# A change to a kernel

A Trainium2 kernel in raw Bass. Each change is traced through the code before it is run; then its result is given, and at the end why.

## The inputs

The reference program's inputs, by name, type and shape:

~~~text
x: float32 [3125, 128]
src: int32 [53125]
dst: int32 [53125]
edge_type_8: int32 [53125]
L0_gnn_W1: float32 [8, 128, 128]
L0_gnn_root1: float32 [128, 128]
L0_gnn_b1: float32 [128]
L0_gnn_W2: float32 [8, 128, 128]
L0_gnn_root2: float32 [128, 128]
L0_gnn_b2: float32 [128]
L0_gnn_W3: float32 [8, 128, 128]
L0_gnn_root3: float32 [128, 128]
L0_gnn_b3: float32 [128]
L1_gnn_W1: float32 [128, 128]
L1_gnn_b1: float32 [128]
L1_gnn_W2: float32 [128, 128]
L1_gnn_b2: float32 [128]
L1_gnn_gamma: float32 [128]
L1_gnn_beta: float32 [128]
~~~

## The kernel

This version passes the check below. Parts that the changes do not touch are left out, as marked.

~~~python
from contextlib import ExitStack
import concourse.bass as bass
from concourse import mybir
ALU = mybir.AluOpType
ACT = mybir.ActivationFunctionType
F32 = mybir.dt.float32
BF16 = mybir.dt.bfloat16
I32 = mybir.dt.int32
I16 = mybir.dt.int16
U8 = mybir.dt.uint8
AXIS_X = mybir.AxisListType.X
ds = bass.ds
P = 128
REL = 8
PARTS = 3
LAYERS = 4
GIN = LAYERS - 1
LAST_REL = GIN - 1
LN_EPS = 1e-5
BN_EPS = 1e-5
LAG = 2
# ... lines 22 to 26 left out
EARLY = 32
HALO = 64
SLOTS = 32
BATCH = 8
SELS = 32
CHUNK = 16
STAGES = 3
# ... lines 34 to 36 left out
BANKS = 2
H_BANKS = 3
A_BANKS = 3
REACH = 12
HOTS = 6
# ... lines 42 to 46 left out
WIDE = 512
XR_RING = 8
FILLS = 4
REGS = 16
FORE = 48
FORE_RING = 12
FORE_PACE = 2
# ... lines 54 to 59 stand in the diff
    tiles, blocks = cdiv(edges, P), cdiv(nodes, P)
    per_block = cdiv(edges, nodes)
    assert (blocks - 1) * per_block < tiles <= blocks * per_block
    assert tiles % CHUNK == 0 and edges == per_block * nodes
    assert all(sum(groups) == blocks for groups in SUM_BLOCKS)
    return tiles, blocks, per_block
def gnn_kernel(nc, x, src_t, dst_t, type_t, limits, w_rel, root_w, bias_w,
               gin_w1, gin_b1, gin_w2, gin_b2, gamma, beta, out, tables, recip_rows, EDGES):
    N, D = x.shape
    TILES, BLOCKS, DEG = plan(N, EDGES)
    LAST = BLOCKS - 1
    FULL = LAST * P
    ND_LAST = N - FULL
    NP = BLOCKS * P
    COLS = TILES + 1
    PAD_NODE = N + 5
    CHUNKS = TILES // CHUNK
    CHUNK_KEYS = CHUNK * P
    GROUPS = cdiv(BLOCKS, 4)
    assert REL * (PAD_NODE + 1) < 2 ** 15
    start_of = [P * (t - t % BATCH) // DEG - LEAD + STEP * (t % BATCH) for t in range(TILES)]
    FORE_STEP = start_of[BATCH] - start_of[0]
    fore_start = [FORE_STEP * (t // BATCH) + STEP * (t % BATCH) - FORE_LEAD for t in range(FORE)]
    FORE_SLACK = max(P * t // DEG - FORE_LEAD - s for t, s in enumerate(fore_start))
    assert all(P * t // DEG - FORE_LEAD >= s for t, s in enumerate(fore_start))
    FORE_LOW, FORE_HIGH = -DEG * FORE_LEAD, DEG * (FORE_SPAN - 1 - FORE_LEAD - FORE_SLACK) - (DEG - 1)
    SLACK = max(P * t // DEG - LEAD - start_of[t] for t in range(TILES))
    LOW, HIGH = -DEG * LEAD, DEG * (SPAN - 1 - LEAD - SLACK) - (DEG - 1)
# ... lines 88 to 91 left out
    def pieces(L, t):
        s, found = start_of[t], []
        for k, (b0, b1) in enumerate(span_of[L]):
# ... lines 95 to 102 left out
    assert all(pieces(L, last[L][k])[0][0] == k and len(pieces(L, last[L][k])) == 2
               for L in range(LAYERS) for k in range(SUMS[L] - 1))
    assert TILES % BATCH == 0 and TILES % REGS == 0 and all(last[L][SUMS[L] - 1] == TILES - 1 for L in range(LAYERS))
# ... lines 106 to 110 left out
    FULL_OUT = H_BANKS + A_BANKS
    TAIL_OUT = N - WIDE * FULL_OUT
    assert len(CHUNKS_OUT) == FULL_OUT + 1 and NA % 4 == 0
    dense_at, after = {}, 0
    for b in range(BLOCKS):
        for part in range(PARTS):
# ... lines 117 to 120 left out
    assert FORE % BATCH == 0
    def key_pieces(t):
        s, found = fore_start[t], []
        for j in range(KEY_BANKS):
            lo, hi = max(s, KEY_BANK * j), min(s + FORE_SPAN, KEY_BANK * (j + 1))
            if lo < hi:
                found.append((j, REL * (lo - KEY_BANK * j), REL * (lo - s), REL * (hi - lo)))
        return found
    KEY_BANKS = cdiv(fore_start[FORE - 1] + FORE_SPAN, KEY_BANK)
    key_tiles = [[t for t in range(FORE) if any(p[0] == j for p in key_pieces(t))] for j in range(KEY_BANKS)]
    assert KEY_BANK * KEY_BANKS <= P * SUM_BLOCKS[0][0] and FORE < first[0][1]
    head_order = [("fore", t) for t in range(FORE_RING)]
    for t in range(FORE_RING, FORE, FORE_PACE):
        head_order += [("tile", FORE + (t - FORE_RING) // FORE_PACE)] + [("fore", f) for f in range(t, t + FORE_PACE)]
    HEAD = FORE + (FORE - FORE_RING) // FORE_PACE
    for j in range(0, KEY_BANKS, 2):
        at = head_order.index(("fore", key_tiles[min(j + 1, KEY_BANKS - 1)][-1])) + 3
        head_order.insert(min(at, len(head_order)), ("banks", j))
# ... lines 139 to 144 stand in the diff
        def sb(name, shape, dt=F32):
            return ctx.enter_context(nc.sbuf_tensor(name, shape, dt))
        def sem(name):
            return ctx.enter_context(nc.semaphore(name))
        x_rows = sb("x_rows", [P, BLOCKS, D])
        xT = sb("xT", [P, NP])
        rows = sb("rows", [P, SLOTS, D])
        sel = sb("sel", [P, SELS, SPAN])
        sel_all = sel[:].rearrange("p a k -> p (a k)")
        w_all = sb("w_all", [P, GIN, REL + 1, D])
        w_gin = sb("w_gin", [P, 2, D])
        vecs = sb("vecs", [P, 8])
        stage = sb("stage", [P, STAGES, REL * D])
        iota = sb("iota", [P, EARLY + NP])
        idx = sb("idx", [P, COLS], I32)
        key_f = sb("key_f", [P, COLS])
        norm = sb("norm", [P, COLS])
        code_lo = sb("code_lo", [P, 2 * TILES])
        code, lo_f = code_lo[:, 0:TILES], code_lo[:, TILES:2 * TILES]
        wide = sb("wide", [P, 4 * P])
        ident = wide[:, 0:P]
        zeros = wide[:, P:3 * P].bitcast(BF16)
        ones = sb("ones", [P, P])
        halo = sb("halo", [1, HALO], I16)
        flag = sb("flag", [P, 2], I32)
        small = sb("small", [P, 8])
        ln_stat = sb("ln_stat", [P, BLOCKS, 6])
        ln_mv = sb("ln_mv", [P, BLOCKS, 2])
        ln_sd = sb("ln_sd", [P, BLOCKS])
        ln_rs = sb("ln_rs", [P, BLOCKS])
        ln_nm = sb("ln_nm", [P, BLOCKS])
        bn = sb("bn", [P, max(SUMS), 6])
        agg_s = sb("agg_s", [P, 2, 4 * P])
        hid = sb("hid", [P, 2, 4 * P])
        key_sums = hid
        count = sb("count", [P, 2, BATCH])
        col_i = sb("col_i", [P, 1], I32)
        rest = sb("rest", [P, 4 * P])
        OWN = 448
        early = sb("early", [P, OWN + BLOCKS * NA // 4])
        adjacency = early[:, OWN:OWN + BLOCKS * NA // 4].bitcast(U8).rearrange("p (b d) -> p b d", d=NA)
        clear = early[:, OWN:OWN + BLOCKS * NA // 4]
        dst_f = early[:, OWN - COLS:OWN]
# ... lines 188 to 191 left out
        dst_i = shared(COLS).bitcast(I32)
        src_i = shared(COLS).bitcast(I32)
        type_i = shared(COLS).bitcast(I32)
        tile_at = shared(COLS).bitcast(I32)
        hi_i = shared(COLS).bitcast(I32)
        xr_rows = shared(BLOCKS * D).rearrange("p (b f) -> p b f", f=D)
        iota_i = shared(EARLY + NP).bitcast(I32)
        all_sums = shared(NP)
        fore_rows = shared(FORE * D).rearrange("p (a f) -> p a f", f=D)
        fore_at = rest[:, 0:FORE].bitcast(I32)
        key_near = rest[:, FORE:2 * FORE]
        shift = rest[:, 2 * FORE:2 * FORE + 3 * P]
        assert taken[-1] <= OWN + BLOCKS * NA // 4
        xn0 = xr_rows
        KEYS = REL * FORE_SPAN
        fore_sel = early[:, taken[6]:taken[6] + FORE_RING * KEYS].rearrange("p (a k) -> p a k", k=KEYS)
        assert taken[7] - taken[6] == EARLY + NP and taken[8] - taken[6] >= FORE_RING * KEYS
        y_rows = xr_rows
        scratch = sb("scratch", [P, BLOCKS * PARTS * D // 2])
        chunks = scratch[:, 0:CHUNK_KEYS + 2 * HALO].bitcast(I16).rearrange("p (a k) -> p a k", a=2)
        HOT = BLOCKS * REACH
        hot = scratch[:, 0:HOTS * HOT // 2].bitcast(BF16).rearrange("p (a k) -> p a k", a=HOTS)
        low = scratch[:, HOTS * HOT // 2:HOTS * (HOT + P) // 2].bitcast(BF16).rearrange("p (a k) -> p a k", a=HOTS)
# ... lines 215 to 220 stand in the diff
        SPARE = FULL_OUT * WIDE
        spare = w_all[:].rearrange("p l r o -> p (l r o)").bitcast(BF16)
        in_stage = stage[:].rearrange("p a k -> p (a k)").bitcast(BF16)
        fills = [room[:, SPARE * n:SPARE * n + SPARE] for room in (in_stage, spare) for n in range(2)]
        assert 2 * SPARE <= 2 * D * ((GIN - 1) * (REL + 1) + REL)
# ... lines 226 to 232 stand in the diff
        y_turn = sel_all[:, 0:2 * 512].rearrange("p (a k) -> p a k", k=512)
        found = rows_flat[:, 0:CHUNK_KEYS]
        def bank(name):
            return ctx.enter_context(nc.psum_tensor(name, [P, 512], F32))
        ps_agg = [bank(f"ps_agg{n}") for n in range(BANKS)]
        ps_h = [bank(f"ps_h{n}") for n in range(H_BANKS)]
        ps_a = [bank(f"ps_a{n}") for n in range(A_BANKS)]
        ps_out = ps_h + ps_a + [ps_agg[(SUMS_TO[GIN] - 2) % BANKS]]
        ps_keys, ps_total, ps_base = ps_a[1], ps_a[0], ps_a[2]
        ps_after, ps_far = ps_a[0], ps_a[1]
# ... lines 243 to 272 left out
        s_fill = sem("s_fill")
# ... lines 274 to 291 left out
        s_xturn = sem("s_xturn")
        s_xT = sem("s_xT")
        s_row = [sem(f"s_row{n}") for n in range(SLOTS)]
        s_sel = sem("s_sel")
# ... lines 296 to 301 stand in the diff
        s_key_bank = sem("s_key_bank")
        s_key_used = sem("s_key_used")
        s_mm = sem("s_mm")
        s_sums = sem("s_sums")
# ... lines 306 to 308 left out
        s_evA = sem("s_evA")
        s_evD = sem("s_evD")
        s_stage = [sem(f"s_stage{n}") for n in range(STAGES)]
# ... lines 312 to 336 left out
        def nodes_of(b):
            return P if b < LAST else ND_LAST
        def wait_sums(eng, L, k, fast):
            if fast and k == SUMS[L] - 1:
                eng.wait_ge(s_mm, (TILES * (L + 1) - FORE) // BATCH)
# ... lines 342 to 345 left out
        def wait_bank(eng, L, k):
# ... lines 347 to 349 left out
            elif SUMS_TO[LAST_REL] <= earlier < SUMS_TO[GIN]:
# ... lines 351 to 353 left out
        def sums_of(L, k):
            return ps_agg[(SUMS_TO[L] + k) % BANKS][:, 0:P * SUM_BLOCKS[L][k]]
# ... lines 356 to 359 left out
        def table_of(L, b):
            return BLOCKS * L + b
        def block_of(b):
            return slice(P * b, P * b + P)
        def turn_x(pe, g):
# ... lines 365 to 368 left out
            for b in range(b0, b1):
                mm = nc.tensor.transpose(ps_agg[g % 2][:, P * (b - b0):P * (b - b0) + P], xn0[:, b, :], ident[:])
            mm.then_inc(s_xturn, 1)
        def transform(pe, L, b, half):
            if half == 0:
# ... lines 374 to 376 left out
                elif b == span_of[L - 1][sums_with[L - 1][b]][0]:
                    if b == 0 and L == 1:
                        pe.wait_ge(s_wr, 16 * (GIN - 1))
                    pe.wait_ge(s_close, SUMS_TO[L - 1] + sums_with[L - 1][b] + 1)
            earlier = 2 * table_of(L, b) + half - H_BANKS
            if earlier >= 0:
                pe.wait_ge((s_evA, s_evD)[earlier % 2], earlier // 2 + 1)
# ... lines 384 to 386 left out
        def open_sums(pe, L, k):
            wait_bank(pe, L, k)
            psum = sums_of(L, k)
            if L < GIN:
                nc.tensor.matmul(psum, w_all[:, L, REL, :], xT[:, nodes_in(L, k)], start=True, stop=False)
# ... lines 392 to 398 left out
        def sum_tile(pe, L, t):
            G = TILES * L + t
            if G % BATCH == 0:
                pe.wait_ge(s_sel, (G - FORE) // BATCH + 1)
            pe.wait_ge(s_row[G % SLOTS], 16 * ((G - FORE) // SLOTS + 1))
            for k, at, in_window, width in pieces(L, t):
                if t == first[L][k]:
                    open_sums(pe, L, k)
                mm = nc.tensor.matmul(sums_of(L, k)[:, at:at + width], rows[:, G % SLOTS, :],
                                      sel[:, G % SELS, in_window:in_window + width], start=False,
                                      stop=(t == last[L][k]))
                if t == last[L][k] and k < SUMS[L] - 1:
                    mm.then_inc(s_sums, 1)
            if t % BATCH == BATCH - 1:
                mm.then_inc(s_mm, 1)
        def fore_tile(pe, t):
            for j, at, in_window, width in key_pieces(t):
                if t == key_tiles[j][0]:
                    if j >= A_BANKS:
                        pe.wait_ge(s_key_bank, j - A_BANKS + 1)
                    nc.tensor.matmul(ps_a[j % A_BANKS][:], zeros[:, 0:P], zeros[:], start=True, stop=False)
            pe.wait_ge(s_fore_sel, t + 1)
            pe.wait_ge(s_fore_row[t // BATCH], 16 * BATCH)
            for j, at, in_window, width in key_pieces(t):
                mm = nc.tensor.matmul(ps_a[j % A_BANKS][:, at:at + width], fore_rows[:, t, :],
                                      fore_sel[:, t % FORE_RING, in_window:in_window + width], start=False,
                                      stop=(t == key_tiles[j][-1]))
            mm.then_inc(s_fore, 1)
        def key_banks(pe, j):
            banks = min(2, KEY_BANKS - j)
            pe.wait_ge(s_key_bank, j + banks)
            by_relation = key_sums[:, 0:banks, :].rearrange("p a (n r) -> p (a n) r", r=REL)
            for r in range(REL):
# ... lines 432 to 437 stand in the diff
                mm = nc.tensor.transpose(sums_of(LAST_REL, k)[:, P * n:P * n + P], hid[:, k % 2, P * n:P * n + P], ident[:])
            mm.then_inc(s_hturn, 1)
        def pairs(pe, a):
            pe.wait_ge(s_low, a + 1)
# ... lines 442 to 444 left out
            nc.tensor.matmul(ps_a[a % A_BANKS][:, 0:HOT], low[:, a % HOTS, :], hot[:, a % HOTS, :],
# ... lines 446 to 453 left out
        def dense(pe, b, part):
            wait_dense(pe, b, part)
            if b == 0 and part == 0:
                pe.wait_ge(s_evA, BLOCKS * GIN)
                pe.wait_ge(s_evD, BLOCKS * GIN)
                pe.wait_ge(s_add, TILES)
            for q in range(FULL_OUT):
                mm = nc.tensor.matmul(ps_out[q][:], xp[:, b, part, :], fill_of(b)[:, WIDE * q:WIDE * q + WIDE],
                                      start=(b == 0 and part == 0), stop=False)
            if part == PARTS - 1:
                mm.then_inc(s_dense, 1)
        def dense_tail(pe, b):
# ... lines 466 to 469 left out
            for part in range(PARTS):
                mm = nc.tensor.matmul(ps_out[FULL_OUT][:, 0:TAIL_OUT], xp[:, b, part, :], fill_tail[:, b, :],
                                      start=(b == 0 and part == 0), stop=(b == LAST and part == PARTS - 1))
            if b == LAST:
                mm.then_inc(s_out, 1)
        def dense_last(pe, q):
            for part in range(PARTS):
                if q == 0:
                    wait_dense(pe, LAST, part)
                mm = nc.tensor.matmul(ps_out[q][:], xp[:, LAST, part, :], fill_of(LAST)[:, WIDE * q:WIDE * q + WIDE],
                                      start=False, stop=(part == PARTS - 1))
            mm.then_inc(s_out, 1)
# ... lines 482 to 491 left out
        def gin_first(pe, k):
            pe.wait_ge(s_close, SUMS_TO[GIN] + k + 1)
# ... lines 494 to 509 left out
        def scalar_xT(act, g):
            b0, b1 = x_groups[g]
            act.wait_ge(s_xturn, g + 1)
            nc.scalar.copy(xT[:, P * b0:P * b1], ps_agg[g % 2][:, 0:P * (b1 - b0)]).then_inc(s_xT, 1)
        def scalar_norm(act, g):
            b0, b1 = x_groups[g]
            act.wait_ge(s_nm0, g + 1)
            for b in range(b0, b1):
                done = nc.scalar.activation(xn0[:, b, :], x_rows[:, b, :], ACT.Relu, bias=ln_nm[:, b:b + 1],
                                            scale=ln_rs[:, b:b + 1])
            done.then_inc(s_xn, 1)
        def key_whole(act, j):
# ... lines 522 to 524 left out
            nc.scalar.copy(key_sums[:, j % 2, :], ps_a[j % A_BANKS][:]).then_inc(s_key_bank, 1)
        def evacuate(eng, copy, L, b, half):
            H = table_of(L, b)
            eng.wait_ge(s_h, 2 * H + half + 1)
            if H >= STAGES:
                eng.wait_ge(s_stage[H % STAGES], 32 * (H // STAGES))
            copy(stage[:, H % STAGES, 512 * half:512 * half + 512], half_bank(L, b, half)[:]
                 ).then_inc((s_evA, s_evD)[half], 1)
        def close_rel(act, L, k, fast):
            wait_sums(act, L, k, fast)
            nc.scalar.activation(xT[:, nodes_in(L, k)], sums_of(L, k), ACT.Relu,
                                 bias=vecs[:, L:L + 1]).then_inc(s_close, 1)
        def close_hid(act, k, fast):
# ... lines 538 to 540 left out
            nc.scalar.activation(hid[:, k % 2, 0:P * SUM_BLOCKS[LAST_REL][k]], sums_of(LAST_REL, k), ACT.Relu,
# ... lines 542 to 546 left out
        def close_ln(act, k, fast):
# ... lines 548 to 551 left out
            for b in range(b0, b1):
                mine = xr_ring[:, b % XR_RING, :] if fast else xr_rows[:, b, :]
                done = nc.scalar.activation(mine, x_rows[:, b, :], ACT.Relu, bias=ln_nm[:, b:b + 1],
                                            scale=ln_rs[:, b:b + 1])
            done.then_inc(s_xr, 1)
# ... lines 557 to 559 left out
        def rest_of(k):
            b0, b1 = span_of[LAST_REL][k]
            return rest[:, 0:D * (b1 - b0)].rearrange("p (b f) -> p b f", f=D)
# ... lines 563 to 565 left out
        def part0(act, k):
            act.wait_ge(s_xr, k + 1)
            nc.scalar.copy(part_of(k, 0), ring_of(k)).then_inc(s_p0, 1)
        def part1(act, k):
            act.wait_ge(s_r1, k + 1)
            nc.scalar.copy(part_of(k, 1), rest_of(k)).then_inc(s_p1, 1)
        def fill(act, b):
            if b == 0:
                act.wait_ge(s_add, TILES)
                for n in range(STAGES):
                    act.wait_ge(s_stage[n], 32 * len([H for H in range(BLOCKS * GIN) if H % STAGES == n]))
            if b >= FILLS:
                act.wait_ge(s_dense, b - FILLS + 1)
            nc.scalar.copy(fill_of(b), adjacency[:, b, 0:SPARE]).then_inc(s_fill, 1)
        def fill_rest(act):
            nc.scalar.copy(fill_tail, adjacency[:, :, SPARE:N]).then_inc(s_tail, 1)
        def close_agg(act, k, fast):
            wait_sums(act, GIN, k, fast)
            if k >= 2:
                act.wait_ge(s_w1, k - 1)
            nc.scalar.copy(agg_s[:, k % 2, 0:P * SUM_BLOCKS[GIN][k]], sums_of(GIN, k)).then_inc(s_close, 1)
        def close_gin(act, k):
            W = P * SUM_BLOCKS[GIN][k]
# ... lines 589 to 591 left out
            nc.scalar.activation(xT[:, nodes_in(GIN, k)], ps_h[1][:, 0:W], ACT.Identity,
                                 bias=vecs[:, 4:5]).then_inc(s_z, 1)
        def hots(act, a):
# ... lines 595 to 599 left out
            if a >= HOTS:
                act.wait_ge(s_step, a - HOTS + 1)
            nc.scalar.activation(hot[:, a % HOTS, :], apart[:, a % 2, :], ACT.Relu, bias=ones[:, 0:1], scale=-1.0
                                 ).then_inc(s_hot, 1)
        def away(act, a):
            if a >= 2:
                act.wait_ge(s_hot, a - 1)
            nc.scalar.activation(apart[:, a % 2, :], iota[:, EARLY:EARLY + HOT], ACT.Abs, bias=code[:, a:a + 1]
# ... lines 608 to 620 left out
        def scalar_layer(act, L, fast, behind_first=None):
            for k in range(SUMS[L]):
                if k == 1 and behind_first:
                    behind_first()
                if L < LAST_REL:
                    close_rel(act, L, k, fast)
                    for b in range(*span_of[L][k]):
                        evacuate(act, nc.scalar.copy, L + 1, b, 0)
                elif L == LAST_REL:
                    close_hid(act, k, fast)
                    close_sd(act, k)
                    close_ln(act, k, fast)
                else:
                    close_agg(act, k, fast)
                    close_gin(act, k)
        def stats_x(dve, g):
            b0, b1 = x_groups[g]
            dve.wait_ge(s_x[g], 16)
            for b in range(b0, b1):
                done = nc.vector.bn_stats(ln_stat[:, b, :], x_rows[:, b, :])
            done.then_inc(s_stat, 1)
            dve.wait_ge(s_stat, g + 1)
            for b in range(b0, b1):
                done = nc.vector.bn_aggr(ln_mv[:, b, :], ln_stat[:, b, :])
            done.then_inc(s_mv, 1)
        def norm_x(dve, g):
# ... lines 647 to 650 left out
            nc.vector.scalar_tensor_tensor(ln_nm[:, b0:b1], ln_mv[:, b0:b1, 0], -1.0, ln_rs[:, b0:b1],
                                           ALU.mult, ALU.mult).then_inc(s_nm0, 1)
        def fore_select(dve, t):
            if t % BATCH == 0:
                dve.wait_ge(s_norm, t // BATCH + 1)
            if t >= FORE_RING:
# ... lines 657 to 662 stand in the diff
                dve.wait_ge(s_chunk[c % 2], 16 * (c // 2 + 1))
            done = nc.vector.tensor_scalar(match[:, t % BATCH, :], chunks[:, c % 2, at:at + 2 * P], key_f[:, t:t + 1],
                                           0.0, ALU.is_equal, ALU.add, accum_out=count[:, t // BATCH % 2, t % BATCH:t % BATCH + 1])
            if t % BATCH == BATCH - 1:
                done.then_inc(s_match, 1)
        def norm_batch(dve, g):
            dve.wait_ge(s_match, g + 1)
            nc.vector.reciprocal(norm[:, BATCH * g:BATCH * g + BATCH], count[:, g % 2, :]).then_inc(s_norm, 1)
        def select(dve, L, t):
            G = TILES * L + t
            if t % BATCH == 0:
                if G >= FORE + SELS:
                    dve.wait_ge(s_mm, (G - FORE - SELS) // BATCH + 1)
                if L == 0:
                    dve.wait_ge(s_norm, t // BATCH + 1)
# ... lines 678 to 684 stand in the diff
                done.then_inc(s_sel, 1)
        def close_residual(dve, k):
            b0, b1 = span_of[LAST_REL][k]
            dve.wait_ge(s_hturn, k + 1)
            nc.vector.tensor_tensor(x_rows[:, b0:b1, :].rearrange("p b f -> p (b f)"),
                                    sums_of(LAST_REL, k),
                                    x_rows[:, b0:b1, :].rearrange("p b f -> p (b f)"), ALU.add).then_inc(s_x1, 1)
            dve.wait_ge(s_x1, k + 1)
            for b in range(b0, b1):
                done = nc.vector.bn_stats(ln_stat[:, b, :], x_rows[:, b, :])
            done.then_inc(s_stat, 1)
            dve.wait_ge(s_stat, GROUPS + k + 1)
            for b in range(b0, b1):
                done = nc.vector.bn_aggr(ln_mv[:, b, :], ln_stat[:, b, :])
            done.then_inc(s_mv, 1)
        def close_rstd(dve, k):
# ... lines 701 to 704 left out
            nc.vector.scalar_tensor_tensor(ln_nm[:, b0:b1], ln_mv[:, b0:b1, 0], -1.0, ln_rs[:, b0:b1],
                                           ALU.mult, ALU.mult).then_inc(s_nm, 1)
# ... lines 707 to 719 left out
        def close_stats(dve, k):
            b0, b1 = span_of[GIN][k]
            dve.wait_ge(s_z, k + 1)
            nc.vector.bn_stats(bn[:, k, :], xT[:, P * b0:P * (b1 - 1) + nodes_of(b1 - 1)]).then_inc(s_bn, 1)
        def code_block(dve):
            nc.vector.tensor_scalar(hi_i, src_i, 7, None, ALU.arith_shift_right).then_inc(s_code, 1)
        def code_low(dve):
            dve.wait_ge(s_code, 1)
            nc.vector.scalar_tensor_tensor(lo_f, hi_i[:, 0:TILES], -float(P), src_i[:, 0:TILES], ALU.mult, ALU.add
                                           ).then_inc(s_code, 1)
        def code_whole(dve):
            nc.vector.scalar_tensor_tensor(code, hi_i[:, 0:TILES], -float(REACH), code, ALU.mult, ALU.subtract
                                           ).then_inc(s_code, 1)
        def code_pads(dve):
# ... lines 734 to 743 left out
        def lows(dve, a):
            if a >= HOTS:
                dve.wait_ge(s_step, a - HOTS + 1)
            nc.vector.tensor_scalar(low[:, a % HOTS, :], iota[:, EARLY:EARLY + P], lo_f[:, a:a + 1], None, ALU.is_equal
                                    ).then_inc(s_low, 1)
        def add(dve, a, node):
# ... lines 750 to 754 left out
            mine = adjacency[:, :, ds(node, REACH)]
# ... lines 756 to 767 left out
        def store_rows(sp, L, b):
            H = table_of(L, b)
            rows_out = h_tables[L][REL * P * b:REL * P * (b + 1), :].rearrange("(p r) o -> p r o", r=REL)
            rows_in = stage[:, H % STAGES, :].rearrange("p (r o) -> p r o", o=D)
            sp.wait_ge(s_evA, H + 1)
            sp.dma_start(rows_out[:, 0:4, :], rows_in[:, 0:4, :]).then_inc(s_stage[H % STAGES], 16)
            sp.wait_ge(s_evD, H + 1)
            sp.dma_start(rows_out[:, 4:8, :], rows_in[:, 4:8, :]).then_inc(s_stage[H % STAGES], 16)
# ... lines 776 to 780 left out
        def load_chunk(sp, c):
            sp.dma_start(chunks[:, c % 2, :], key_rows[0:1, CHUNK_KEYS * c:CHUNK_KEYS * (c + 1) + 2 * HALO].broadcast_to(
                [P, CHUNK_KEYS + 2 * HALO])).then_inc(s_chunk[c % 2], 16)
        def wait_table(pool, L):
            if L == GIN:
                pool.wait_ge(s_xr_out, 16 * SUMS[LAST_REL])
                return
            for n in range(STAGES):
                pool.wait_ge(s_stage[n], 32 * len([H for H in range(BLOCKS * (L + 1)) if H % STAGES == n]))
# ... lines 790 to 796 left out
        def _(sp):
# ... lines 798 to 811 left out
            sp.dma_start(w_all[:, 0, 0:REL, :], w_rel[0].rearrange("r f o -> f r o")).then_inc(s_w0, 16)
# ... lines 813 to 818 left out
            sp.dma_start(key_rows[0:1, HALO + whole * P * P:HALO + COLS * P].rearrange("o (p k) -> (o p) k", k=P),
                         key_turn[0:COLS - whole * P, whole, :]).then_inc(s_key_out, 16)
            sp.dma_start(key_rows[0:1, 0:HALO], halo[:]).then_inc(s_key_out, 16)
# ... lines 822 to 837 left out
            def load_w():
                for L in range(1, GIN):
                    sp.dma_start(w_all[:, L, 0:REL, :], w_rel[L].rearrange("r f o -> f r o")).then_inc(s_wr, 16)
# ... lines 841 to 859 left out
            with sp.Else():
# ... lines 861 to 866 left out
                for L in range(1, GIN):
# ... lines 868 to 871 left out
            for q in range(GROUPS):
                b0, b1 = x_groups[q]
                n = nodes_of(b1 - 1)
# ... lines 875 to 879 left out
        def _(pool):
# ... lines 881 to 886 left out
            nc.gpsimd.iota(tile_at[:], pattern=[[P, COLS]], base=0, channel_multiplier=0).then_inc(s_pool_const, 1)
            nc.gpsimd.iota(fore_at, pattern=[[REL * FORE_STEP, FORE // BATCH], [REL * STEP, BATCH]], base=-REL * FORE_LEAD,
                           channel_multiplier=0).then_inc(s_pool_const, 1)
            nc.gpsimd.iota(iota_i, pattern=[[1, EARLY + NP]], base=-EARLY, channel_multiplier=0).then_inc(s_pool_const, 1)
            pool.wait_ge(s_src, 32)
            pool.wait_ge(s_x0, 16 * GROUPS)
            for t in range(FORE):
                pool.indirect_dma_start(fore_rows[:, t, :], None, x0_table,
                                        bass.IndirectOffsetOnAxis(ap=src_i[:, t:t + 1], axis=0)
# ... lines 896 to 898 left out
            fast = pool.value_load(flag[0:1, 0:1], min_val=0, max_val=1)
            def gather(L, slot, column, landed):
                table = h_tables[L] if L < GIN else xr_table
                pool.indirect_dma_start(rows[:, slot, :], None, table,
# ... lines 903 to 914 stand in the diff
                    wait_table(pool, L)
                    with pool.Fori(0, TILES) as t:
                        pool.wait_ge(g_idx, TILES * L + t + 1)
                        pool.sem_inc(g_asked, 1)
                        gather(L, 0, col_i[:], g_row)
        @block.scalar
        def _(act):
            act.dma_start(dst_i, dst_t[:, 0:COLS]).then_inc(s_edges, 16)
            act.dma_start(type_i[:], type_t[:, 0:COLS]).then_inc(s_src, 16)
            act.dma_start(src_i[:], src_t[:, 0:COLS]).then_inc(s_src, 16)
# ... lines 925 to 927 left out
            whole = COLS // P
# ... lines 929 to 933 left out
            nc.scalar.copy(key_turn[:, 0:whole, :], ps_keys[:, 0:whole * P].rearrange("p (q k) -> p q k", k=P)
                           ).then_inc(s_key_copy, 1)
            nc.scalar.copy(key_turn[0:COLS - whole * P, whole, :],
                           ps_keys[0:COLS - whole * P, whole * P:whole * P + P]).then_inc(s_key_copy, 1)
            scalar_xT(act, 0)
            for g in range(GROUPS):
                if g + 1 < GROUPS:
                    scalar_xT(act, g + 1)
                for b in range(*x_groups[g]):
                    evacuate(act, nc.scalar.copy, 0, b, 0)
                    evacuate(act, nc.scalar.copy, 0, b, 1)
                if g == 2:
                    act.wait_ge(s_pool_const, 5)
                    nc.scalar.copy(iota[:], iota_i).then_inc(s_iota, 1)
            act.wait_ge(s_w, 16 * (GIN + GIN + 2 + 4))
            act.wait_ge(s_flag, 1)
            fast = act.value_load(flag[0:1, 0:1], min_val=0, max_val=1)
            with act.If(fast != 0):
                for j in range(KEY_BANKS):
                    key_whole(act, j)
                def clear_adjacency():
                    act.wait_ge(s_key_out, 48)
# ... lines 956 to 961 stand in the diff
                    act.wait_ge(s_clear, BLOCKS)
                    own = adjacency[:, 0, 0:P]
# ... lines 964 to 970 stand in the diff
                        hots(act, t)
                    for k in range(SUMS[1]):
                        if last[1][k] + 1 == t:
                            close_rel(act, 1, k, True)
                    for b in range(BLOCKS):
                        if turn_of(1, b, 0) + 1 == t:
                            evacuate(act, nc.scalar.copy, 2, b, 0)
# ... lines 978 to 982 left out
                for b in range(BLOCKS):
                    todo.append((0 if b < FILLS else dense_at[b - FILLS, PARTS - 1] + 1, b, fill, (b,)))
                todo.append((1, 0, fill_rest, ()))
                for when, n, work, given in sorted(todo, key=lambda item: item[:2]):
                    work(act, *given)
# ... lines 988 to 993 left out
            with act.Else():
                act.wait_ge(s_x0, 16 * GROUPS)
                for L in range(LAYERS):
                    index = idx if L < GIN else src_i
                    with act.Fori(0, TILES) as t:
                        act.wait_ge(g_mm, BLOCKS * TILES * L + BLOCKS * t + 1)
                        nc.scalar.copy(col_i[:], index[:, ds(t, 1)]).then_inc(g_idx, 1)
# ... lines 1001 to 1011 left out
        def _(dve):
# ... lines 1013 to 1022 left out
            nc.vector.tensor_scalar(dst_pad, dst_i, 0.0, float(PAD_NODE + 1), ALU.is_lt, ALU.mult
# ... lines 1024 to 1030 left out
            nc.vector.scalar_tensor_tensor(key_f[:], dst_f, float(REL), type_i[:], ALU.mult, ALU.add
# ... lines 1032 to 1036 left out
            dst, after, far = dst_f[:, 0:TILES], ps_after[:, 0:TILES], ps_far[:, 0:TILES]
            dve.wait_ge(s_pool_const, 3)
            nc.vector.scalar_tensor_tensor(dev, dst, float(DEG), tile_at[:, 0:TILES], ALU.mult, ALU.subtract
                                           ).then_inc(s_broke, 1)
            dve.wait_ge(s_base, 1)
            nc.vector.tensor_tensor(code, dst, ps_base[:, 0:TILES], ALU.subtract).then_inc(s_diff, 1)
            dve.wait_ge(s_shifted, 1)
            nc.vector.tensor_tensor(broke[:, 0, :], after, dst, ALU.is_lt)
            dve.wait_ge(s_diff, 1)
            nc.vector.tensor_scalar(broke[:, 4, :], code, float(REACH - 1), None, ALU.is_gt).then_inc(s_diff, 1)
# ... lines 1047 to 1052 stand in the diff
            nc.vector.tensor_tensor(broke[:, 1, :], far, dst, ALU.is_le).then_inc(s_broke, 1)
            dve.wait_ge(s_diff, 2)
            nc.vector.scalar_tensor_tensor(broke[:, 4, :], dst, float(N), broke[:, 4, :], ALU.is_lt, ALU.mult)
            dve.wait_ge(s_broke, 2)
            nc.vector.scalar_tensor_tensor(broke[:, 1, :], dst, float(N), broke[:, 1, :], ALU.is_lt, ALU.mult
                                           ).then_inc(s_broke, 1)
            dve.wait_ge(s_broke, 3)
            nc.vector.reduce_sum(small[:, 0:1], all_broke, AXIS_X).then_inc(s_metric, 1)
            nc.vector.scalar_tensor_tensor(idx[:], src_i[:], float(REL), type_i[:], ALU.mult, ALU.add
                                           ).then_inc(s_idx, 1)
            dve.wait_ge(s_pool_const, 4)
            nc.vector.tensor_tensor(key_near, key_f[:, 0:FORE], fore_at, ALU.subtract).then_inc(s_near, 1)
            dve.wait_ge(s_total, 1)
            nc.vector.tensor_scalar(flag[:, 0:1], ps_total[:, 0:1], 0.0, None, ALU.is_equal).then_inc(s_flag, 1)
            dve.wait_ge(s_flag, 1)
            fast = dve.value_load(flag[0:1, 0:1], min_val=0, max_val=1)
            with dve.If(fast != 0):
# ... lines 1070 to 1078 left out
                match_to(min(CHUNK * 2, FORE + BATCH))
# ... lines 1080 to 1083 left out
                match_to(FORE + BATCH)
                for t in range(FORE, HEAD + SELS - BATCH, BATCH):
# ... lines 1086 to 1088 left out
                    for f in range(FORE_RING + FORE_PACE * (t - FORE), min(FORE_RING + FORE_PACE * (t - FORE + BATCH), FORE)):
                        fore_select(dve, f)
                    done_to = t + BATCH
                AHEAD = SELS - BATCH
                for s in range(done_to, turn_of(0, LAST, 1) + AHEAD + 1):
# ... lines 1094 to 1102 stand in the diff
                dve.wait_ge(s_match, TILES // BATCH)
                nc.vector.tensor_copy(base_i[0:1, :], dst_f[0:1, 0:TILES]).then_inc(s_base_i, 1)
                dve.wait_ge(s_base_i, 1)
                AHEAD = ADD_BEHIND - A_BEHIND
# ... lines 1107 to 1132 left out
                for s in range(TILES):
                    select(dve, L, s)
                    while todo and todo[0][0] <= s:
                        when, n, work, given = todo.pop(0)
                        work(dve, *given)
                for when, n, work, given in todo:
                    work(dve, *given)
# ... lines 1140 to 1147 left out
            with dve.Else():
                dve.wait_ge(s_iota, 1)
                nc.vector.memset(norm[:], 0.0).then_inc(g_found, 1)
                for c in range(CHUNKS):
                    dve.wait_ge(s_chunk[c % 2], 16 * (c // 2 + 1))
                    with dve.Fori(0, TILES) as t:
                        step = 3 * TILES * c + 3 * t
                        dve.wait_ge(g_found, step + 1)
                        nc.vector.tensor_scalar(found, chunks[:, c % 2, HALO:HALO + CHUNK_KEYS], key_f[:, ds(t, 1)],
                                                None, ALU.is_equal).then_inc(g_found, 1)
# ... lines 1158 to 1163 left out
                nc.vector.tensor_scalar(norm[:], norm[:], 1.0, None, ALU.max).then_inc(g_count, 1)
                dve.wait_ge(g_count, 1)
                nc.vector.reciprocal(norm[:], norm[:]).then_inc(g_count, 1)
                dve.wait_ge(g_count, 2)
                dve.sem_inc(g_add, 1)
                for L in range(LAYERS):
# ... lines 1170 to 1173 left out
                    with dve.Fori(0, TILES) as t:
                        for b in range(BLOCKS):
                            step = BLOCKS * TILES * L + BLOCKS * t + b
                            dst = dst_f[:, ds(t, 1)]
                            if L < GIN:
                                nc.vector.tensor_scalar(sel_all[:, 0:P], iota[:, EARLY + P * b:EARLY + P * b + P], dst, norm[:, ds(t, 1)],
                                                        ALU.is_equal, ALU.mult).then_inc(g_sel, 1)
                            else:
                                nc.vector.tensor_scalar(sel_all[:, 0:P], iota[:, EARLY + P * b:EARLY + P * b + P], dst, None,
                                                        ALU.is_equal).then_inc(g_sel, 1)
                            dve.wait_ge(g_mm, step + 2)
                            dve.wait_ge(g_add, step + 1)
                            nc.vector.tensor_tensor(all_sums[:, block_of(b)], all_sums[:, block_of(b)],
                                                    ps_a[0][:, 0:P], ALU.add).then_inc(g_add, 1)
# ... lines 1188 to 1197 left out
                dve.wait_ge(s_bn, SUMS[GIN])
                nc.vector.bn_aggr(small[:, 1:3], bn[:, 0:SUMS[GIN], :].rearrange("p b s -> p (b s)")).then_inc(s_fin, 1)
# ... lines 1200 to 1202 left out
            nc.vector.tensor_tensor(small[:, 5:6], small[:, 4:5], vecs[:, 5:6], ALU.mult).then_inc(s_fin, 1)
            dve.wait_ge(s_fin, 3)
            nc.vector.tensor_tensor(small[:, 7:8], small[:, 1:2], small[:, 5:6], ALU.mult).then_inc(s_fin, 1)
# ... lines 1206 to 1208 left out
            for q in range(GROUPS):
                b0, b1 = x_groups[q]
                dve.wait_ge(s_yturn, q + 1)
                nc.vector.tensor_tensor(y_rows[:, b0:b1, :].rearrange("p b f -> p (b f)"),
                                        ps_agg[q % BANKS][:, 0:D * (b1 - b0)],
                                        x_rows[:, b0:b1, :].rearrange("p b f -> p (b f)"), ALU.add).then_inc(s_yout, 1)
        @block.tensor
        def _(pe):
# ... lines 1217 to 1219 left out
            for q in range(cdiv(COLS, P)):
                n = min(P, COLS - P * q)
                mm = nc.tensor.transpose(ps_keys[0:n, P * q:P * q + P], key_f[:, P * q:P * q + n], ident[:])
            mm.then_inc(s_key_turn, 1)
# ... lines 1224 to 1234 left out
            shifted(ps_far, HALO)
# ... lines 1236 to 1248 left out
            pe.wait_ge(s_w, 16 * (GIN + GIN + 2 + 4))
# ... lines 1250 to 1252 left out
            with pe.If(fast != 0):
# ... lines 1254 to 1257 left out
                    elif what == "tile":
                        sum_tile(pe, 0, n)
                    else:
                        key_banks(pe, n)
# ... lines 1262 to 1267 stand in the diff
                            for half in range(2):
                                if turn_of(L, b, half) == t:
                                    transform(pe, L + 1, b, half)
# ... lines 1271 to 1273 left out
                                transform(pe, L + 1, b, half)
                for a in range(TILES - A_BEHIND, TILES):
                    pairs(pe, a)
# ... lines 1277 to 1282 stand in the diff
                    for b in range(LAST):
                        for part in range(PARTS):
                            if dense_at[b, part] == t:
                                dense(pe, b, part)
# ... lines 1287 to 1291 left out
                for b in range(LAST):
                    for part in range(PARTS):
# ... lines 1294 to 1306 left out
            with pe.Else():
                pe.sem_inc(g_mm, 1)
                for L in range(LAYERS):
                    with pe.Fori(0, TILES) as t:
                        pe.wait_ge(g_row, 16 * TILES * L + 16 * t + 16)
                        for b in range(BLOCKS):
# ... lines 1313 to 1315 left out
                            nc.tensor.matmul(ps_a[0][:, 0:P], rows[:, 0, :], sel_all[:, 0:P], start=True, stop=True
                                             ).then_inc(g_mm, 1)
                    pe.wait_ge(g_add, BLOCKS * TILES * (L + 1) + 1)
                    for k in range(SUMS[L]):
                        open_sums(pe, L, k)
                        nc.tensor.matmul(sums_of(L, k), ident[:], all_sums[:, nodes_in(L, k)], start=False,
# ... lines 1322 to 1331 left out
            for q in range(GROUPS):
# ... lines 1333 to 1336 left out
                for b in range(b0, b1):
                    at = P * (b - b0)
                    mm = nc.tensor.transpose(ps_agg[q % BANKS][:, at:at + P], y_turn[:, q % 2, at:at + P], ident[:])
                mm.then_inc(s_yturn, 1)
def kernel(x, src, dst, edge_type_8, L0_gnn_W1, L0_gnn_root1, L0_gnn_b1, L0_gnn_W2, L0_gnn_root2, L0_gnn_b2,
# ... lines 1342 to 1346 left out
    N, D = x.shape
# ... lines 1348 to 1354 left out
    j, late = t // per_block, t % per_block >= LAG
# ... lines 1356 to 1379 left out
~~~

## The check

Each version is built for the chip and then run in the instruction-level simulator with its race detector on. The run must end, and the outputs must be finite and agree with the reference within bounds. A version can fail by a data race, a semaphore race, a deadlock, NaN or inf, wrong values, a read of memory that it has not written, or a refusal by the build. The simulator fills memory that was never written with NaN and refuses most reads of bytes that still belong to an earlier tile.

## Change 1, to the kernel above

~~~diff
--- before.py
+++ after.py
@@ -54,6 +54,10 @@
 FORE_SPAN = 48
 FORE_LEAD = 18
 KEY_BANK = 64
+LATE_TILES = 7
+LATE_BLOCKS = 2
+LATE_AT = 96
+LATE_SUM = 10
 def cdiv(a, b):
     return -(-a // b)
 def plan(nodes, edges):
@@ -139,6 +143,10 @@
     assert HEAD < last[0][0] and HEAD - FORE < SELS
     key_rows = nc.dram_tensor("key_rows", (1, HALO + COLS * P), I16, kind="Internal").ap()
     h_tables = [nc.dram_tensor(f"h_table{l}", (NP * REL, D), F32, kind="Internal").ap() for l in range(GIN)]
+    NOT_LATE = P * (BLOCKS - LATE_BLOCKS)
+    late_blocks = range(BLOCKS - LATE_BLOCKS, BLOCKS)
+    LATE_KEYS = REL * KEY_BANK
+    assert LATE_TILES < BATCH and 2 * LATE_BLOCKS >= 2 and P * LATE_TILES < DEG * KEY_BANK
     x0_table = nc.dram_tensor("x0_table", (NP, D), F32, kind="Internal").ap()
     xr_table = nc.dram_tensor("xr_table", (NP, D), F32, kind="Internal").ap()
     with ExitStack() as ctx:
@@ -215,6 +223,15 @@
         apart = scratch[:, HOTS * (HOT + P) // 2:HOTS * (HOT + P) // 2 + 2 * HOT].rearrange("p (a k) -> p a k", a=2)
         xp = scratch[:].bitcast(BF16).rearrange("p (b a f) -> p b a f", a=PARTS, f=D)
         base_i = key_f[:, 0:TILES].bitcast(I32)
+        late = sb("late", [P, 3, LATE_TILES])
+        late_idx, late_norm, late_src = late[:, 0, :].bitcast(I32), late[:, 1, :], late[:, 2, :]
+        room = CHUNK_KEYS + 2 * HALO
+        late_edges = scratch[:, room:room + LATE_BLOCKS * LATE_KEYS].rearrange("p (a k) -> p a k", k=LATE_KEYS)
+        room += LATE_BLOCKS * LATE_KEYS
+        late_from = scratch[:, room:room + 2 * LATE_BLOCKS * P].rearrange("p (a k) -> p a k", a=2)
+        room += 2 * LATE_BLOCKS * P
+        late_to = scratch[:, room:room + 2 * LATE_KEYS].rearrange("p (a k) -> p a k", a=2)
+        assert room + 2 * LATE_KEYS <= BLOCKS * PARTS * D // 2 and HOTS * (HOT + P) // 2 + 2 * HOT <= CHUNK_KEYS + 2 * HALO
         key_turn = agg_s[:, 0, 0:2 * P].bitcast(I16).rearrange("p (q k) -> p q k", k=P)
         match = agg_s[:].rearrange("p a k -> p (a k)").bitcast(BF16).rearrange("p (a k) -> p a k", a=BATCH)
         xr_ring = agg_s[:].rearrange("p a (b f) -> p (a b) f", f=D)
@@ -226,7 +243,8 @@
         fill_tail = code_lo[:].bitcast(BF16)[:, 0:BLOCKS * TAIL_OUT].rearrange("p (b d) -> p b d", d=TAIL_OUT)
         rows_flat = rows[:].rearrange("p a k -> p (a k)")
         dst_pad = rows_flat[:, 0:COLS]
-        all_broke = rows_flat[:, COLS:COLS + 5 * TILES + 2 * FORE]
+        all_broke = rows_flat[:, COLS:COLS + 5 * TILES + 2 * FORE + LATE_TILES]
+        late_broke = all_broke[:, 5 * TILES + 2 * FORE:]
         broke = all_broke[:, 0:5 * TILES].rearrange("p (a t) -> p a t", t=TILES)
         fore_broke = all_broke[:, 5 * TILES:5 * TILES + 2 * FORE].rearrange("p (a t) -> p a t", t=FORE)
         dev = norm[:, 0:TILES]
@@ -296,6 +314,9 @@
         s_nm0 = sem("s_nm0")
         s_x0 = sem("s_x0")
         s_near = sem("s_near")
+        s_late_made = sem("s_late_made")
+        s_late_used = sem("s_late_used")
+        s_late_edges = sem("s_late_edges")
         s_fore_sel = sem("s_fore_sel")
         s_fore = sem("s_fore")
         s_fore_row = [sem(f"s_fore_row{n}") for n in range(FORE // BATCH)]
@@ -432,6 +453,22 @@
                 mm = nc.tensor.matmul(sums_of(0, 0)[:, KEY_BANK * j:KEY_BANK * (j + banks)], w_all[:, 0, r, :],
                                       by_relation[:, :, r], start=False, stop=False)
             mm.then_inc(s_key_used, 1)
+        def late_pairs(pe, t):
+            pe.wait_ge(s_late_made, t + 2)
+            for n in range(LATE_BLOCKS):
+                mm = nc.tensor.matmul(ps_a[n][:], late_from[:, t % 2, P * n:P * n + P], late_to[:, t % 2, :],
+                                      start=(t == 0), stop=(t == LATE_TILES - 1))
+            mm.then_inc(s_late_used, 1)
+        def late_sums(pe, L):
+            pe.wait_ge(s_evA, BLOCKS * (L + 1))
+            pe.wait_ge(s_evD, BLOCKS * (L + 1))
+            pe.wait_ge(s_late_edges, LATE_BLOCKS)
+            for n, b in enumerate(late_blocks):
+                count, slot = nodes_of(b), table_of(L, b) % STAGES
+                by_relation = late_edges[0:count, n, :].rearrange("p (n r) -> p n r", r=REL)
+                for r in range(REL):
+                    nc.tensor.matmul(sums_of(L, 0)[:, 0:KEY_BANK], stage[0:count, slot, D * r:D * r + D],
+                                     by_relation[:, :, r], start=False, stop=False)
         def turn_back(pe, k):
             pe.wait_ge(s_close, SUMS_TO[LAST_REL] + k + 1)
             for n in range(SUM_BLOCKS[LAST_REL][k]):
@@ -657,6 +694,19 @@
                 dve.wait_ge(s_fore, t - FORE_RING + 1)
             nc.vector.tensor_scalar(fore_sel[:, t % FORE_RING, :], iota[:, EARLY:EARLY + KEYS], key_near[:, t:t + 1],
                                     norm[:, t:t + 1], ALU.is_equal, ALU.mult).then_inc(s_fore_sel, 1)
+        def late_columns(dve):
+            n = LATE_TILES
+            nc.vector.scalar_tensor_tensor(late_idx, src_i[:, 0:n], float(NOT_LATE), idx[:, 0:n], ALU.is_lt, ALU.mult)
+            nc.vector.scalar_tensor_tensor(late_norm, src_i[:, 0:n], float(NOT_LATE), norm[:, 0:n], ALU.is_lt, ALU.mult)
+            nc.vector.tensor_copy(late_src, src_i[:, 0:n]).then_inc(s_late_made, 1)
+        def late_tile(dve, t):
+            dve.wait_ge(s_late_made, t + 1)
+            if t >= 2:
+                dve.wait_ge(s_late_used, t - 1)
+            nc.vector.tensor_scalar(late_from[:, t % 2, :], iota[:, EARLY + NOT_LATE:EARLY + NOT_LATE + LATE_BLOCKS * P],
+                                    late_src[:, t:t + 1], None, ALU.is_equal)
+            nc.vector.tensor_scalar(late_to[:, t % 2, :], iota[:, EARLY:EARLY + LATE_KEYS], key_f[:, t:t + 1],
+                                    norm[:, t:t + 1], ALU.is_equal, ALU.mult).then_inc(s_late_made, 1)
         def match_tile(dve, t):
             c, at = t // CHUNK, P * (t % CHUNK)
             if t % CHUNK == 0:
@@ -678,7 +728,8 @@
             mine, dst = sel[:, G % SELS, :], dst_f[:, t:t + 1]
             here = iota[:, EARLY + start_of[t]:EARLY + start_of[t] + SPAN]
             if L < GIN:
-                done = nc.vector.tensor_scalar(mine, here, dst, norm[:, t:t + 1], ALU.is_equal, ALU.mult)
+                weight = late_norm[:, t:t + 1] if L and t < LATE_TILES else norm[:, t:t + 1]
+                done = nc.vector.tensor_scalar(mine, here, dst, weight, ALU.is_equal, ALU.mult)
             else:
                 done = nc.vector.tensor_scalar(mine, here, dst, None, ALU.is_equal)
             if t % BATCH == BATCH - 1:
@@ -903,12 +954,25 @@
                                         bass.IndirectOffsetOnAxis(ap=column, axis=0)).then_inc(landed, 16)
             with pool.If(fast != 0):
                 for L in range(GIN):
-                    wait_table(pool, L)
+                    if L == 0:
+                        wait_table(pool, L)
+                    else:
+                        for n in range(STAGES):
+                            before = [H for H in range(table_of(L, late_blocks[0])) if H % STAGES == n]
+                            pool.wait_ge(s_stage[n], 32 * len(before))
+                        pool.wait_ge(s_late_made, 1)
                     for t in range(0 if L else FORE, TILES):
                         G = TILES * L + t
+                        if L and t == LATE_TILES:
+                            wait_table(pool, L)
                         if G % BATCH == 0 and G >= FORE + SLOTS:
                             pool.wait_ge(s_mm, (G + BATCH - SLOTS - FORE) // BATCH)
-                        gather(L, G % SLOTS, idx[:, t:t + 1], s_row[G % SLOTS])
+                        if L and t < LATE_TILES:
+                            pool.indirect_dma_start(rows[:, G % SLOTS, :], None, h_tables[L][0:REL * NOT_LATE, :],
+                                                    bass.IndirectOffsetOnAxis(ap=late_idx[:, t:t + 1], axis=0)
+                                                    ).then_inc(s_row[G % SLOTS], 16)
+                        else:
+                            gather(L, G % SLOTS, idx[:, t:t + 1], s_row[G % SLOTS])
             with pool.Else():
                 pool.wait_ge(g_count, 2)
                 for L in range(LAYERS):
@@ -956,6 +1020,7 @@
                     act.wait_ge(s_x0, 16 * GROUPS)
                     act.wait_ge(s_fore, FORE)
                     act.wait_ge(s_code, CODES)
+                    act.wait_ge(s_late_made, 1)
                     for b in range(BLOCKS):
                         nc.scalar.copy(clear[:, NA // 4 * b:NA // 4 * (b + 1)],
                                        wide[:, P:P + 1].to_broadcast([P, NA // 4])).then_inc(s_clear, 1)
@@ -964,7 +1029,12 @@
                     own = bass.AP(own.tensor, own.offset, [own.ap[0], [NA + P, LAST], [1, P]])
                     nc.scalar.copy(own, ident.unsqueeze(1).to_broadcast([P, LAST, P])).then_inc(s_clear, 1)
                     nc.scalar.copy(adjacency[:, LAST, FULL:N], ident[:, 0:ND_LAST]).then_inc(s_clear, 1)
-                scalar_layer(act, 0, True, clear_adjacency)
+                def after_first():
+                    clear_adjacency()
+                    act.wait_ge(s_late_used, LATE_TILES)
+                    for n in range(LATE_BLOCKS):
+                        nc.scalar.copy(late_edges[:, n, :], ps_a[n][:]).then_inc(s_late_edges, 1)
+                scalar_layer(act, 0, True, after_first)
                 act.wait_ge(s_match, TILES // BATCH)
                 for t in range(turn_of(1, LAST, 1) + 2):
                     if t < TILES:
@@ -1047,6 +1117,7 @@
             dve.wait_ge(s_broke, 1)
             nc.vector.tensor_scalar(broke[:, 2, :], dev, float(LOW), None, ALU.is_lt)
             nc.vector.tensor_scalar(broke[:, 3, :], dev, float(HIGH), None, ALU.is_gt)
+            nc.vector.tensor_scalar(late_broke, key_f[:, 0:LATE_TILES], float(LATE_KEYS), None, ALU.is_ge)
             nc.vector.tensor_scalar(fore_broke[:, 0, :], dev[:, 0:FORE], float(FORE_LOW), None, ALU.is_lt)
             nc.vector.tensor_scalar(fore_broke[:, 1, :], dev[:, 0:FORE], float(FORE_HIGH), None, ALU.is_gt)
             dve.wait_ge(s_shifted, 2)
@@ -1094,9 +1165,12 @@
                     if s < TILES:
                         select(dve, 0, s)
                         match_to(s + BATCH + 1)
-                    for n, work in enumerate((code_block, code_low, code_whole, code_pads)):
-                        if s == done_to + BATCH * n:
+                    for n, work in enumerate((late_columns, code_block, code_low, code_whole, code_pads)):
+                        if s == done_to + 2 * n:
                             work(dve)
+                    for t in range(LATE_TILES):
+                        if s == LATE_AT + 2 * t + BATCH:
+                            late_tile(dve, t)
                     for b in range(BLOCKS):
                         if turn_of(0, b, 1) + AHEAD == s:
                             evacuate(dve, nc.vector.tensor_copy, 1, b, 1)
@@ -1262,6 +1336,10 @@
                 for L in range(LAST_REL):
                     for t in range(0 if L else HEAD, TILES):
                         sum_tile(pe, L, t)
+                        if L == 0 and t in range(LATE_AT, LATE_AT + 2 * LATE_TILES, 2):
+                            late_pairs(pe, (t - LATE_AT) // 2)
+                        if L and t == LATE_SUM:
+                            late_sums(pe, L)
                         if L == 1 and t >= A_BEHIND:
                             pairs(pe, t - A_BEHIND)
                         for b in range(BLOCKS):
@@ -1277,6 +1355,8 @@
                 L = LAST_REL
                 for t in range(TILES):
                     sum_tile(pe, L, t)
+                    if t == LATE_SUM:
+                        late_sums(pe, L)
                     for k in range(SUMS[L]):
                         if last[L][k] + 3 == t:
                             turn_back(pe, k)
~~~

### Trace

1. Hunks in order.
- Constants: 7 late tiles, 2 late blocks, `LATE_AT = 96`, `LATE_SUM = 10`.
- `NOT_LATE`, `late_blocks`, `LATE_KEYS` = 8*64 = 512, asserts.
- SBUF: new tile `late`; `late_edges`, `late_from`, `late_to` carved from `scratch` behind `chunks`.
- `all_broke` grows by 7 columns of `rows`.
- Semaphores `s_late_made`, `s_late_used`, `s_late_edges`.
- PE: `late_pairs` writes `ps_a[0]`, `ps_a[1]`; `late_sums` reads `stage` and `late_edges`, adds to `sums_of(L, 0)`.
- DVE: `late_columns`, `late_tile`; `select` takes `late_norm` for early tiles of layers 1 and 2.
- Pool: gathers of tiles 0 to 6 start before the last two blocks are stored.
- Act: `clear_adjacency` waits on `s_late_made`; `after_first` copies `ps_a` to `late_edges`.
- DVE: `late_broke`; code steps spaced by 2 instead of 8; `late_tile` calls.
- PE: calls of `late_pairs` in layer 0, `late_sums` in layers 1 and 2.

2. Space. `FULL_OUT` is 6 and `WIDE` 512, so N exceeds 3072 and BLOCKS is at least 25. With 25, `scratch` has 25*3*64 = 4800 words. `chunks` takes 2048+128 = 2176, then 1024, 512 and 1024 make 4736. The hot side is 6*428/2 + 600 = 1884, under 2176. Both parts of the assert hold.

3. Is `late_broke` fed by finished data, and reduced after it is written? It reads `key_f` behind `dve.wait_ge(s_shifted, 1)`, and PE's printed order puts the transposes of `key_f` before the shifts. It precedes instructions of the same strict-FIFO engine whose increments satisfy `dve.wait_ge(s_broke, 3)`. Both ends hold.

4. DVE `late_columns`. HEAD = 48 + 36/2 = 66; the earlier loop has t = 48, 56, ..., 88, so `done_to` = 96. It runs at s = 96, and the code steps at 98, 100, 102, 104. `norm` columns 0 to 6 come from batch 0, already waited on by `fore_select`. `src_i` lies in the region that act clears; `act.wait_ge(s_late_made, 1)` closes that. `code_low` keeps its wait on `s_code`; the inside of `code_pads` is left out.

5. Do `late_tile` and `late_pairs` lock up? `late_tile(0)` is at s = 104, with `s_late_made` = 1, and raises it to 2; `late_pairs(0)` after PE tile 96 wants 2. DVE's slot wait at s = 104 is (104-48-32)//8+1 = 4, while PE behind tile 95 has posted 6. Middle trip, t = 3 at s = 110: `s_late_used` >= 2 comes after tile 98, whose selects were released at s = 103. Last, t = 6 at s = 116: `s_late_used` >= 5 comes after tile 104, whose batch ends at s = 111. PE must also pass transforms with turns up to 103, needing evacuations that DVE issues 24 turns later; `turn_of` is left out. With halves spaced 4 tiles or more it fits; no cycle can be shown from the printed lines.

6. `late_pairs` on PSUM. Each output is [128, 512] fp32, one bank, `start` only at t = 0, stop at t = 6. Earlier occupants of `ps_a` are the key banks, whose readers `key_banks` awaited through `s_key_bank`. Interleaved matmuls go to `ps_agg` and `ps_h`, so the accumulation flags are undisturbed. `late_to` reads `key_f` inside the loop; `base_i` overwrites it only after the loop.

7. Act in `after_first` waits for 7 on `s_late_used`, met after PE tile 108. What PE needs from act, group 0's close and evacuations among it, is issued before k = 1, provided group 1 closes past tile 108; the group sizes are left out. `late_edges` lies past `chunks`, so chunk loads do not touch it.

8. Pool's early gathers. For slot n the wait is 32 times the stores before block BLOCKS-2. Later stores in one slot cannot begin until the earlier complete, by `eng.wait_ge(s_stage[H % STAGES], 32 * (H // STAGES))`, so the count cannot be filled by a later DMA. The table slice ends at row 8*NOT_LATE, and late sources get index 0 and weight 0. This satisfies the DMA page of the Trainium skill: the full count means the data landed.

9. `late_sums` reads a buffer whose table rows PE never read before: `stage[0:count, slot, D * r:D * r + D]`, with `slot = table_of(L, b) % STAGES`. Its writes are covered by the `s_evA` and `s_evD` waits at BLOCKS*(L+1). What holds back the next writer?
Layer 1: with 25 blocks, H = 48 and 49, slots 0 and 1. The next occupants are H = 51 and 52, blocks 1 and 2 of table 2. Their evacuation waits on `s_h` of a transform that PE issues after layer 1's first window closes, behind `late_sums` at t = 10. Ordered.

10. Layer 2: H = 73 and 74, slots 1 and 2. No table 3 follows, but `fills` lists `in_stage` first: fill 0 is stage words 0 to 1535, fill 1 words 1536 to 3071. Slot 1 is words 1024 to 2047 and slot 2 is 2048 to 3071, so fills 0 and 1 overwrite both.
The writer is act: `nc.scalar.copy(fill_of(b), adjacency[:, b, 0:SPARE])`. Its waits at b = 0 are `act.wait_ge(s_add, TILES)` and `s_stage[n]` at the full count. For b below FILLS there is no `s_dense` wait.

11. Does either wait imply that PE is past `late_sums(pe, 2)`? `s_stage` counts only the store DMAs reading `stage`; the PE read posts nothing there. `s_add` = TILES follows the last adds, and the last `pairs` are issued in `for a in range(TILES - A_BEHIND, TILES)`, before layer 2's tile 0. So the adds do not depend on layer 2's tile 10 through PE. The matmuls of `late_sums` increment no semaphore at all. Act's sorted list gives fills 0 to 3 the key 0, ahead of the closes of layer 2, so act has not waited there for a layer 2 window either. The lines between (978-982, and DVE's 1107-1132) are left out, but `fill` is printed whole and the diff adds no wait to it.

12. Can they meet in time? PE at t = 10 needs gathers 7 to 10, issued only after `wait_table(pool, 2)`, the same full `s_stage` counts that fill 0 awaits. Fill 0 can therefore be ready before PE reaches tile 10. The architecture page of the Trainium skill says engines are independent and order only through semaphores; here none links the read to the write. A fill that wins would also replace table rows by bf16 pairs.

13. Remaining: `late_edges` against `xp`. The parts are written after layer 2's window closes, which PE posts behind `late_sums`; that pair is ordered. Reuse of `ps_a` by `pairs` depends on waits at 442-444, left out.

14. Weighing: the unordered PE read of `stage` in layer 2 against act's fills 0 and 1 is shown by printed lines on any schedule. Wrong values would be its consequence, and the race detector should meet the unordered pair first. A deadlock through `turn_of` is only possible. The forecast is a data race on `stage`.

Verdict before the run: it fails with a data race (chance of passing: 8 in 100).

### Result

The version failed with a data race.

~~~text
RaceCondition: Single-core race (core 0)
READ(stage) without proper synchronization with prior op WRITE(stage) which is Activation instruction #1029, but this READ is only synchronized with Activation instructions through #1028.
Prior Instruction I-7357 : ACT TensorCopy wait:S[s_stage2]>=800 out=[dt.bfloat16@stage_set:[[6144, 128], [1, 3072]]] in=[dt.uint8@early_set+1792:[[80192, 128], [1, 3072]]]  update:S[s_fill]++1
Current Instruction I-19480 :  PE Matmult wait:S[s_late_edges]>=2 out=[dt.float32@ps_agg0_set:[[512, 128], [1, 64]]] in=[dt.float32@scratch_set+2176:[[4800, 128], [8, 64]], dt.float32@stage_set+1024:[[3072, 128], [1, 128]]] start_tensor_calc=False stop_tensor_calc=False tile_size=(128, 128) tile_position=(0, 0) 
~~~

## Trying a fix

Steps 9 to 12 found this fault. The prior write is fill 0's `TensorCopy`, 3072 words of `stage` behind `s_stage2` >= 800; the read is layer 2's `late_sums` in slot 1, word 1024. The repair must let `fill` count that read's completion.

~~~diff
--- before.py
+++ after.py
@@ -468,6 +468,7 @@
                 by_relation = late_edges[0:count, n, :].rearrange("p (n r) -> p n r", r=REL)
                 for r in range(REL):
-                    nc.tensor.matmul(sums_of(L, 0)[:, 0:KEY_BANK], stage[0:count, slot, D * r:D * r + D],
-                                     by_relation[:, :, r], start=False, stop=False)
+                    mm = nc.tensor.matmul(sums_of(L, 0)[:, 0:KEY_BANK], stage[0:count, slot, D * r:D * r + D],
+                                          by_relation[:, :, r], start=False, stop=False)
+            mm.then_inc(s_late_used, 1)
         def turn_back(pe, k):
             pe.wait_ge(s_close, SUMS_TO[LAST_REL] + k + 1)
@@ -609,4 +610,5 @@
         def fill(act, b):
             if b == 0:
+                act.wait_ge(s_late_used, LATE_TILES + LAST_REL)
                 act.wait_ge(s_add, TILES)
                 for n in range(STAGES):
~~~

`s_late_used` ends at 7 + 2 = 9, all increments from PE in order, so older waits keep their meaning and 9 implies layer 2's read is complete. The risk is a deadlock: act now stands at fill 0 until PE passes tile 10 of layer 2. Table 2's evacuations precede that fill, and layer 2's first window closes later, so PE likely needs nothing held back. Wrong values after this point remain possible. Chance of passing: 87 in 100.

The patched version passed the check.

The run confirms that act's wait for 9 on `s_late_used` orders the fills behind layer 2's read, without a deadlock; nothing was run on a chip. It cures the fault. The cause's "3072 words of `stage`" is false: they are 3072 bf16 elements, 1536 words. Given up is any overlap of fills 0 to 3 with the stretch before that read, though fills 2 and 3 write `spare`, not `stage`. The forecast's "likely" guessed at left-out lines.

## Why change 1 failed

The deciding rule is the one on the Trainium skill's architecture page: engines are independent and ordered only by semaphores. Before the change the full `s_stage` counts were enough, because the printed readers of stored rows were the store DMAs that post them. PE is a reader that they never counted. A chip is exposed to the same hazard: a fill that wins replaces table rows. Not run there.

The trace in hindsight. Steps 10 and 11 decided it, and they hold. The recounts hold too: 4736 of 4800 words, 1884 under 2176, `done_to` 96, slots 1 and 2.

Step 5's turn spacing, step 7's group sizes, step 11's sorted list and step 13's waits of `pairs` rested on left-out lines. The patched version keeps the late tiles, the `after_first` copies and the `ps_a` reuse, so its pass settles the doubts of steps 5, 7 and 13 for the simulator; step 11's is settled by the race message, which finds the fill and the read unordered. No second fault appeared, and the possible deadlock did not either. Nothing is settled about the chip.

To carry over. When a change gives a staging buffer a new reader on another engine, check every later write to those bytes, under the same name or another: a wait that counts only the old readers, here the store DMAs, does not by itself cover the new one.
